# A change to a kernel

A Trainium2 kernel in Tile for eight cores. Each change is traced through the code before it is run; then its result is given, and at the end why.

## The inputs

From the reference program:

~~~python
kernel_name = 'mk_pixart_resid_d1_seqx_r8_bc4d80'
~~~

The reference program's inputs, by name, type and shape, before any split over the cores:

~~~text
x: bfloat16 [16, 128, 128]
ctx_1024: bfloat16 [16, 128, 128]
cond_1024: bfloat16 [16, 128]
L0_xcond_fusion_W: bfloat16 [128, 256]
L0_xcond_fusion_b: bfloat16 [128]
L0_xcond_ln_gamma: bfloat16 [128]
L0_xcond_ln_beta: bfloat16 [128]
L0_ffn_Wq: bfloat16 [128, 128]
L0_ffn_bq: bfloat16 [128]
L0_ffn_Wk: bfloat16 [128, 128]
L0_ffn_bk: bfloat16 [128]
L0_ffn_Wv: bfloat16 [128, 128]
L0_ffn_bv: bfloat16 [128]
L0_ffn_Wo: bfloat16 [128, 128]
L0_ffn_bo: bfloat16 [128]
L0_ffn_router_w: bfloat16 [128, 1]
L0_ffn_router_b: bfloat16 [1]
L0_ffn_W1: bfloat16 [4, 128, 512]
L0_ffn_b1: bfloat16 [4, 512]
L0_ffn_W2: bfloat16 [4, 512, 128]
L0_ffn_b2: bfloat16 [4, 128]
L0_ffn_ln1_g: bfloat16 [128]
L0_ffn_ln1_b: bfloat16 [128]
L0_ffn_ln2_g: bfloat16 [128]
L0_ffn_ln2_b: bfloat16 [128]
~~~

## The kernel

This version passes the check below.

~~~python
import numpy as np
import ml_dtypes
from concourse import mybir
ACT = mybir.ActivationFunctionType
OP = mybir.AluOpType
AX = mybir.AxisListType
BF = mybir.dt.bfloat16
F16 = mybir.dt.float16
F32 = mybir.dt.float32
I32 = mybir.dt.int32
P = 128
EPS = 1e-5
NB = 2
BIG = 1e30
_CORES = ("core_a", "core_b", "hbm")
def input_shard_spec():
    return {"x": (_CORES, None, None)}
R_COND, R_GAM, R_BET, R_FB, R_BV, R_BO, R_RW, R_G1, R_B1, R_B2 = 0, 4, 5, 6, 7, 8, 9, 10, 11, 12
NA, NBV = 6, 7
NV = NA + NBV
def _consts():
    eye = np.eye(P, dtype=np.float32)
    cen = eye - 1.0 / P
    return np.concatenate([eye, cen, -cen], 1).astype(np.float16)
def _consts2():
    t = np.zeros((P, 3 * P), np.float32)
    t[0, 0:P] = 1.0
    for c in range(2):
        t[c, P + c * P:P + (c + 1) * P] = 1.0
    return t.astype(np.float16)
def _masks():
    t = np.zeros((P, 4, P), np.float32)
    for e in range(4):
        t[e, e] = -BIG
    return t.reshape(P, 4 * P).astype(ml_dtypes.bfloat16)
def _chunksel():
    t = np.zeros((P, 4, P), np.float32)
    for c in range(4):
        t[32 + c, c] = 1.0
    return t.reshape(P, 4 * P).astype(ml_dtypes.bfloat16)
def _consts32():
    t = np.zeros((P, 8), np.float32)
    for p in range(P):
        t[p, (p % 64) // 16] = 1.0
    t[:4, 4] = [0, 1, 2, 3]
    return t
HOPS = {"PA": 197, "PD": 197, "DP": 176, "AP": 163, "AD": 152, "DA": 152, "DD": 127, "AA": 127, "AG": 61, "DG": 68,
        "GD": 70, "GA": 70, "GP": 110, "PP": 0, "GG": 60, "PG": 150}
class Sched:
    def __init__(self):
        self.free = {}
        self.events = {}
        self.fill = lambda gap: None
    def run(self, gens, starts, prio):
        live = []
        for i, g in enumerate(gens):
            s = [starts[i], None, g, prio[i], None]
            if self.advance(s):
                live.append(s)
        while live:
            ready = [s for s in live if s[1][0] != "W" or s[1][1] in self.events]
            again = False
            for s in ready:
                if s[1][0] == "W":
                    s[0] = max(s[0], self.events[s[1][1]])
                    if not self.advance(s):
                        live.remove(s)
                    again = True
            if again:
                continue
            s = min(ready, key=lambda s: max(s[0], self.free.get(s[1][0], 0)) + s[3])
            eng, dur = s[1]
            st = max(s[0], self.free.get(eng, 0))
            if eng == "P":
                self.fill(st - self.free.get(eng, 0))
            self.free[eng] = st + dur
            s[0], s[4] = st + dur, eng
            if not self.advance(s):
                live.remove(s)
            if eng == "P":
                self.fill(None)
    def advance(self, s):
        try:
            while True:
                y = next(s[2])
                if y[0] == "S":
                    self.events[y[1]] = s[0] + 150
                    continue
                s[1] = y
                if s[4] and y[0] != "W":
                    s[0] += HOPS.get(s[4] + y[0], 110)
                return True
        except StopIteration:
            return False
def kernel(tc, ins, outs):
    nc = tc.nc
    out = outs[0]
    V, S, PE, G = nc.vector, nc.scalar, nc.tensor, nc.gpsimd
    ctab = nc.inline_tensor(_consts(), "ctab")
    ctab2 = nc.inline_tensor(_consts2(), "ctab2")
    ctab32 = nc.inline_tensor(_consts32(), "ctab32")
    cmask = nc.inline_tensor(_masks(), "cmask")
    csel = nc.inline_tensor(_chunksel(), "csel")
    with tc.sbuf_pool(name="w", bufs=1) as wp, tc.sbuf_pool(name="t", bufs=2) as tp, tc.psum_pool(name="ps", bufs=1) as pp:
        def bank(i, name):
            return pp.tile([P, 512], F32, name=name, tag=f"k{i}", bufs=1)
        dz = wp.tile([P, 512], F16, name="dz")
        V.memset(dz[:], 0.0)
        warm = [bank(6, "warm0"), 0]
        def dummy(n):
            if warm[0] is not None:
                PE.matmul(warm[0][:, 0:n], lhsT=dz[:, 0:P], rhs=dz[:, 0:n], start=True, stop=True)
        def fill(gap):
            if gap is None:
                dummy(P)
            elif gap > 250:
                for _ in range(min(int(gap * 0.6 / 107), 24)):
                    dummy(P)
        x_t = wp.tile([P, NB, P], BF, name="x_t")
        nc.sync.dma_start(out=x_t[:], in_=ins["x"].rearrange("b s h -> s b h"))
        cc = wp.tile([P, 3 * P], F16, name="cc")
        nc.scalar.dma_start(out=cc[:], in_=ctab[:])
        ident, cen, cneg = (cc[:, i * P:(i + 1) * P] for i in range(3))
        wctx = wp.tile([P, 4, P], BF, name="wctx")
        nc.sync.dma_start(out=wctx[:], in_=ins["ctx_1024"][0:4].rearrange("l h i -> h l i"))
        vA = wp.tile([NA, P], BF, name="vA")
        vB = wp.tile([NBV, P], BF, name="vB")
        def vload(eng, nm, t, r):
            src = ins[nm]
            src = src[:].unsqueeze(0) if len(src.shape) == 1 else src[:, :].rearrange("a b -> b a")
            eng.dma_start(out=t[r:r + 1, :], in_=src)
        nc.sync.dma_start(out=vA[0:4, :], in_=ins["cond_1024"][0:4, :])
        vload(nc.scalar, "L0_xcond_ln_gamma", vA, R_GAM)
        vload(nc.scalar, "L0_xcond_ln_beta", vA, R_BET)
        S.preload_act_table_set("sigmoid_and_others")
        for i, nm in enumerate(("L0_xcond_fusion_b", "L0_ffn_bv", "L0_ffn_bo", "L0_ffn_router_w", "L0_ffn_ln1_g", "L0_ffn_ln1_b", "L0_ffn_ln2_b")):
            vload(nc.gpsimd if i < 4 else nc.sync, nm, vB, i)
        cc2 = wp.tile([P, 3 * P], F16, name="cc2")
        nc.sync.dma_start(out=cc2[:], in_=ctab2[:])
        onesr, sel2 = cc2[:, 0:P], cc2[:, P:3 * P]
        fw = wp.tile([P, 2, P], BF, name="fw")
        nc.sync.dma_start(out=fw[:], in_=ins["L0_xcond_fusion_W"].rearrange("h (d i) -> h d i", d=2))
        wqkvo = wp.tile([P, 4, P], BF, name="wqkvo")
        for i, nm in ((3, "L0_ffn_Wo"), (0, "L0_ffn_Wq"), (1, "L0_ffn_Wk"), (2, "L0_ffn_Wv")):
            nc.sync.dma_start(out=wqkvo[:, i, :], in_=ins[nm][:, :])
        c32 = wp.tile([P, 8], F32, name="c32")
        nc.sync.dma_start(out=c32[:], in_=ctab32[:])
        qkb = wp.tile([P, 2, 8, 16], BF, name="qkb")
        V.memset(qkb[:], 0.0)
        V.memset(qkb[0:2, 1, :, 8:9], 1.0)
        nc.sync.dma_start(out=qkb[0:2, 0, :, 0:8], in_=ins["L0_ffn_bq"].rearrange("(g h d) -> g h d", g=2, h=8))
        nc.sync.dma_start(out=qkb[0:2, 1, :, 0:8], in_=ins["L0_ffn_bk"].rearrange("(g h d) -> g h d", g=2, h=8))
        rb = wp.tile([4, 1], BF, name="rb")
        nc.sync.dma_start(out=rb[:], in_=ins["L0_ffn_router_b"][:].unsqueeze(0).broadcast_to([4, 1]))
        b1m = wp.tile([P, 4, P], BF, name="b1m")
        nc.sync.dma_start(out=b1m[:].rearrange("p e f -> p (e f)"), in_=cmask[:])
        nc.sync.dma_start(out=b1m[32:36, :, :], in_=ins["L0_ffn_b1"].rearrange("e (c f) -> c e f", c=4))
        nmr = []
        for b in range(NB):
            t = wp.tile([P, 4, P], BF, name=f"nmr{b}")
            nc.sync.dma_start(out=t[:].rearrange("p e f -> p (e f)"), in_=csel[:])
            nmr.append(t)
        b2r = wp.tile([P, P], BF, name="b2r")
        G.memset(b2r[:], 0.0)
        nc.sync.dma_start(out=b2r[0:4, :], in_=ins["L0_ffn_b2"][:, :])
        g2b = wp.tile([P, P], BF, name="g2b")
        nc.sync.dma_start(out=g2b[:], in_=ins["L0_ffn_ln2_g"][:].unsqueeze(0).broadcast_to([P, P]))
        w1 = wp.tile([P, 4, 512], BF, name="w1")
        nc.sync.dma_start(out=w1[:], in_=ins["L0_ffn_W1"].rearrange("e i f -> i e f"))
        w2 = wp.tile([P, 4, 4, P], BF, name="w2")
        nc.sync.dma_start(out=w2[:], in_=ins["L0_ffn_W2"].rearrange("e (c f) h -> f e c h", c=4))
        mhalf = wp.tile([P, 2], F32, name="mhalf")
        G.memset(mhalf[:], -0.5)
        epsc = wp.tile([P, 1], F32, name="epsc")
        G.memset(epsc[:], EPS)
        msched = tc.manual_schedule(engines={mybir.EngineType.PE, mybir.EngineType.Activation, mybir.EngineType.DVE, mybir.EngineType.Pool})
        msched.__enter__()
        for _ in range(7):
            dummy(512)
        mvs = wp.tile([P, NB, 2], F32, name="mvs")
        vex = wp.tile([P, NB], F32, name="vex")
        rsx = wp.tile([P, NB], F32, name="rsx")
        xT = wp.tile([P, NB, P], F16, name="xT")
        xhT = wp.tile([P, NB, P], F16, name="xhT")
        wT = wp.tile([P, 4, P], BF, name="wT")
        vc = wp.tile([P, NV], F32, name="vc")
        vcb = wp.tile([P, NV], BF, name="vcb")
        nub = wp.tile([P, 4], F32, name="nub")
        gam = vc[:, R_GAM:R_GAM + 1]
        betb = vcb[:, R_BET:R_BET + 1]
        wg = wp.tile([P, 3, P], F16, name="wg")
        cg = wp.tile([P, P], F16, name="cg")
        ub = wp.tile([P, 4], F32, name="ub")
        cbr = wp.tile([P, P], F16, name="cbr")
        V.memset(cbr[:], 0.0)
        pw = bank(7, "pw")
        def xln(b):
            st = tp.tile([P, 6], F32, name=f"stx{b}")
            yield "D", 202
            V.bn_stats(out=st[:], in_=x_t[:, b, :])
            yield "D", 75
            V.bn_aggr(out=mvs[:, b, :], in_=st[:])
            yield "D", 69
            V.tensor_scalar(out=vex[:, b:b + 1], in0=mvs[:, b, 1:2], scalar1=EPS, scalar2=None, op0=OP.add)
            yield "G", 505
            G.tensor_tensor(out=rsx[:, b:b + 1], in0=vex[:, b:b + 1], in1=mhalf[:, 0:1], op=OP.pow)
            xh = tp.tile([P, P], F16, name=f"xh{b}")
            yield "D", 223
            V.tensor_scalar(out=xh[:], in0=x_t[:, b, :], scalar1=mvs[:, b, 0:1], scalar2=rsx[:, b:b + 1], op0=OP.subtract, op1=OP.mult)
            pt = bank(2 * b, f"pt{b}")
            yield "P", 110
            PE.matmul(pt[:, 0:P], lhsT=xh[:], rhs=ident, start=True, stop=True)
            yield "D", 198
            V.tensor_copy(out=xhT[:, b, :], in_=pt[:, 0:P])
            yield from layer0(b)
            yield "S", f"gates{b}"
        def prep_w0():
            yield "P", 440
            for l in range(4):
                PE.matmul(pw[:, l * P:(l + 1) * P], lhsT=wctx[:, l, :], rhs=ident, start=True, stop=True)
            yield "A", 158
            S.copy(out=wT[:, 0, :], in_=pw[:, 0:P])
            pv = bank(5, "pv")
            yield "P", 30
            PE.matmul(pv[:, 0:NA], lhsT=vA[:], rhs=ident[0:NA, 0:NA], start=True, stop=True)
            yield "D", 75
            V.tensor_copy(out=vc[:, 0:NA], in_=pv[:, 0:NA])
            yield "D", 69
            V.tensor_scalar(out=nub[:, 0:1], in0=vc[:, 0:1], scalar1=-1.0, scalar2=None, op0=OP.mult)
            yield "D", 69
            V.tensor_copy(out=vcb[:, 0:NA], in_=vc[:, 0:NA])
            yield from prep_gru()
        def prep_vb():
            pv = bank(7, "pv2")
            yield "P", 30
            PE.matmul(pv[:, 0:NBV], lhsT=vB[:], rhs=ident[0:NBV, 0:NBV], start=True, stop=True)
            yield "D", 75
            V.tensor_copy(out=vc[:, NA:NV], in_=pv[:, 0:NBV])
            yield "D", 69
            V.tensor_copy(out=vcb[:, NA:NV], in_=vc[:, NA:NV])
        def prep_gru():
            yield "A", 300
            S.copy(out=wT[:, 1:4, :], in_=pw[:, P:4 * P].rearrange("p (l h) -> p l h", l=3))
            yield "D", 160
            V.tensor_scalar(out=cg[:], in0=cen, scalar1=gam, scalar2=None, op0=OP.mult)
            yield "D", 230
            V.tensor_scalar(out=wg[:], in0=wT[:, 1:4, :], scalar1=gam, scalar2=None, op0=OP.mult)
            pb = bank(7, "pb")
            yield "P", 120
            for l in range(1, 4):
                PE.matmul(pb[:, l:l + 1], lhsT=wT[:, l, :], rhs=betb, start=True, stop=True)
            PE.matmul(pb[0:1, P:2 * P], lhsT=betb, rhs=cen, start=True, stop=True)
            yield "D", 70
            V.tensor_tensor(out=ub[:, 1:4], in0=pb[:, 1:4], in1=vc[:, 1:4], op=OP.add)
            yield "D", 70
            V.tensor_scalar(out=nub[:, 1:4], in0=ub[:, 1:4], scalar1=-1.0, scalar2=None, op0=OP.mult)
            yield "D", 200
            V.tensor_copy(out=cbr[0:1, :], in_=pb[0:1, P:2 * P])
            yield "S", "wgru"
        bankB = {}
        ucount = [0]
        def ubank():
            i = 4 + ucount[0] % 2
            ucount[0] += 1
            return bank(i, f"pu{ucount[0]}")
        hcrF = {}
        def gates(b, d, l, pu):
            a = tp.tile([P, P], F32, name=f"a{b}{d}", tag=f"a{b}{d}")
            ac = tp.tile([P, P], F32, name=f"ac{b}{d}", tag=f"ac{b}{d}")
            th = tp.tile([P, P], F32, name=f"th{b}{d}", tag=f"th{b}{d}")
            nb_ = tp.tile([P, P], F32, name=f"nb{b}{d}", tag=f"nb{b}{d}")
            yield "A", 251
            S.activation(out=a[:], in_=pu[:, 0:P], func=ACT.Sigmoid, bias=nub[:, l:l + 1], scale=-1.0)
            yield "A", 251
            S.activation(out=th[:], in_=pu[:, 0:P], func=ACT.Tanh, bias=ub[:, l:l + 1] if l else vc[:, 0:1], scale=1.0)
            yield "D", 135
            V.tensor_scalar(out=ac[:], in0=a[:], scalar1=1e-8, scalar2=None, op0=OP.max)
            yield "D", 202
            V.scalar_tensor_tensor(out=nb_[:], in0=a[:], scalar=1.0, in1=th[:], op0=OP.subtract, op1=OP.mult)
            return ac, nb_
        def after(b, d, l, ac, nb_, hprev):
            g = 2 * b + d
            h = tp.tile([P, P], F16, name=f"h{b}{d}", tag=f"h{b}{d}")
            rv = slice(None, None, -1) if d else slice(None)
            pB = bankB[g]
            if l > 0:
                yield "P", 220
                PE.matmul(pB[:, 0:P], lhsT=hprev[:], rhs=cg[:], start=True, stop=False)
                PE.matmul(pB[:, 0:P], lhsT=onesr, rhs=cbr[:], start=False, stop=False)
            yield "D", 316
            V.tensor_tensor_scan(out=h[:, rv], data0=ac[:, rv], data1=nb_[:, rv], initial=0.0, op0=OP.mult, op1=OP.add)
            yield "P", 110
            PE.matmul(pB[:, 0:P], lhsT=h[:], rhs=cneg, start=(l == 0), stop=True)
            jk = tp.tile([P, P + 1], BF, name=f"jk{b}{d}", tag=f"jk{b}{d}")
            ve = tp.tile([P, 1], F32, name=f"ve{b}{d}", tag=f"ve{b}{d}")
            r = tp.tile([P, 1], F32, name=f"r{b}{d}", tag=f"r{b}{d}")
            yield "A", 251
            S.activation(out=jk[:], in_=pB[:, 0:P + 1], func=ACT.Square, scale=P ** -0.5, accum_out=ve[:])
            yield "G", 505
            G.tensor_tensor(out=r[:], in0=ve[:], in1=mhalf[:, 0:1], op=OP.pow)
            ht = tp.tile([P, P], F16, name=f"ht{b}{d}", tag=f"ht{b}{d}")
            yield "D", 258
            V.tensor_scalar(out=ht[:], in0=pB[:, 0:P], scalar1=r[:], scalar2=None, op0=OP.mult)
            yield "P", 110
            PE.matmul(pB[:, 2 * P:3 * P], lhsT=ht[:], rhs=ident, start=True, stop=True)
            hn = tp.tile([P, P], F16, name=f"hcr{b}{d}", tag=f"hcr{b}{d}")
            yield "A", 158
            S.copy(out=hn[:], in_=pB[:, 2 * P:3 * P])
            return hn
        shared0 = {}
        def layer0(b):
            pu = ubank()
            yield "P", 110
            PE.matmul(pu[:, 0:P], lhsT=wT[:, 0, :], rhs=xhT[:, b, :], start=True, stop=True)
            shared0[b] = yield from gates(b, 0, 0, pu)
        def stream(b, d):
            g = 2 * b + d
            yield "W", f"gates{b}"
            yield "W", "wgru"
            if g not in bankB:
                bankB[g] = bank(g, f"pB{g}")
                V.memset(bankB[g][:, P:P + 1], float(np.sqrt(P * EPS)))
            hn = yield from after(b, d, 0, *shared0[b], None)
            for l in range(1, 4):
                pu = ubank()
                yield "P", 110
                PE.matmul(pu[:, 0:P], lhsT=wg[:, l - 1, :], rhs=hn[:], start=True, stop=True)
                ac, nb_ = yield from gates(b, d, l, pu)
                hn = yield from after(b, d, l, ac, nb_, hn)
            hcrF[g] = hn
            yield "S", f"h{g}"
        fT = wp.tile([P, 2, P], BF, name="fT")
        fgt = wp.tile([P, 2, P], F16, name="fgt")
        fgc = wp.tile([P, 2, P], F16, name="fgc")
        fcol = wp.tile([P, 1], F16, name="fcol")
        woT = wp.tile([P, P], BF, name="woT")
        woc = wp.tile([P, P], F16, name="woc")
        rows = wp.tile([P, 3, P], F16, name="rows")
        G.memset(rows[:], 0.0)
        wpad = wp.tile([P, 2, 16, 16], BF, name="wpad")
        rb32 = wp.tile([4, 1], F32, name="rb32")
        nmx, va, mks = [], [], []
        for b in range(NB):
            mks.append(wp.tile([P, P], BF, name=f"mk{b}"))
            G.memset(mks[b][:], 0.0)
            nmx.append(wp.tile([P, 2, 8, 16], BF, name=f"nmx{b}"))
            va.append(wp.tile([P, 16, 9], BF, name=f"va{b}"))
        def prep_late():
            pf = bank(7, "pf")
            yield "P", 640
            for d in range(2):
                PE.matmul(pf[:, d * P:(d + 1) * P], lhsT=fw[:, d, :], rhs=ident, start=True, stop=True)
                PE.matmul(pf[:, (2 + d) * P:(3 + d) * P], lhsT=fw[:, d, :], rhs=cen, start=True, stop=True)
            yield "A", 264
            S.copy(out=fT[:], in_=pf[:, 0:2 * P].rearrange("p (d h) -> p d h", d=2))
            yield "A", 358
            S.activation(out=fgc[:], in_=pf[:, 2 * P:4 * P].rearrange("p (d h) -> p d h", d=2), func=ACT.Copy, scale=gam)
            yield "D", 200
            V.tensor_scalar(out=fgt[:], in0=fT[:], scalar1=gam, scalar2=None, op0=OP.mult)
            pf2 = bank(7, "pf2")
            yield "P", 200
            PE.matmul(pf2[:, 0:P], lhsT=wqkvo[:, 3, :], rhs=ident, start=True, stop=True)
            for d in range(2):
                PE.matmul(pf2[:, P:P + 1], lhsT=fT[:, d, :], rhs=betb, start=(d == 0), stop=(d == 1))
            yield "D", 70
            V.tensor_tensor(out=fcol[:], in0=pf2[:, P:P + 1], in1=vc[:, R_FB:R_FB + 1], op=OP.add)
            yield "A", 158
            S.copy(out=woT[:], in_=pf2[:, 0:P])
            pr = bank(7, "pr")
            yield "P", 110
            PE.matmul(pr[:, 0:P], lhsT=woT[:], rhs=cen, start=True, stop=True)
            yield "A", 158
            S.copy(out=woc[:], in_=pr[:, 0:P])
            yield "P", 700
            PE.matmul(pr[0:1, P:2 * P], lhsT=fcol[:], rhs=cen, start=True, stop=True)
            PE.matmul(pr[0:1, 2 * P:3 * P], lhsT=fcol[:], rhs=ident, start=True, stop=False)
            PE.matmul(pr[0:1, 2 * P:3 * P], lhsT=vcb[:, R_B2:R_B2 + 1], rhs=ident, start=False, stop=True)
            PE.matmul(pr[0:1, 3 * P:4 * P], lhsT=vcb[:, R_BO:R_BO + 1], rhs=cen, start=True, stop=False)
            PE.matmul(pr[0:1, 3 * P:4 * P], lhsT=vcb[:, R_BV:R_BV + 1], rhs=woc[:], start=False, stop=True)
            yield "A", 400
            S.copy(out=rows[0:1].rearrange("p c h -> p (c h)"), in_=pr[0:1, P:4 * P])
            yield "S", "late"
        def prep_pool():
            yield "G", 500
            G.memset(wpad[:], 0.0)
            for i in range(2):
                yield "G", 230
                G.tensor_copy(out=wpad[:, i, :, 0:8], in_=wqkvo[:, i, :].rearrange("p (h d) -> p h d", d=8))
            for b in range(NB):
                yield "G", 300
                G.memset(nmx[b][:], 0.0)
                G.memset(va[b][:, :, 8:9], 1.0)
            yield "G", 100
            G.tensor_copy(out=rb32[:], in_=rb[:])
        def xtrans(b):
            pt = bank(7, f"ptx{b}")
            yield "P", 110
            PE.matmul(pt[:, 0:P], lhsT=x_t[:, b, :], rhs=ident, start=True, stop=True)
            yield "A", 158
            S.copy(out=xT[:, b, :], in_=pt[:, 0:P])
        def chain(*gens):
            for g in gens:
                yield from g
        scount = [0]
        table = []
        def sbank():
            units = (4, 5, 7, 6) if scount[0] < 24 else (4, 5, 7)
            i = units[scount[0] % len(units)]
            scount[0] += 1
            if i == 6:
                warm[0] = None
            elif scount[0] == 25:
                warm[0] = bank(6, "warm1")
            return bank(i, f"ss{scount[0]}")
        ys = [wp.tile([P, P], BF, name=f"y{b}") for b in range(NB)]
        every = [wp.tile([P, 8, P], BF, name=f"every{b}") for b in range(NB)]
        sc = 8 ** -0.5
        def rsq(b, nm, var):
            l = tp.tile([P, 1], F32, name=f"l{nm}{b}")
            r = tp.tile([P, 1], F32, name=f"r{nm}{b}")
            yield "A", 94
            S.activation(out=l[:], in_=var, func=ACT.Ln, bias=epsc[:], scale=1.0)
            yield "A", 94
            S.activation(out=r[:], in_=l[:], func=ACT.Exp, scale=-0.5)
            return r
        def lnorm(b, nm, ps):
            jk = tp.tile([P, P], BF, name=f"j{nm}{b}")
            ve = tp.tile([P, 1], F32, name=f"v{nm}{b}")
            yield "A", 251
            S.activation(out=jk[:], in_=ps, func=ACT.Square, scale=P ** -0.5, accum_out=ve[:])
            r = yield from rsq(b, nm, ve[:])
            t = tp.tile([P, P], F16, name=f"n{nm}{b}")
            yield "D", 258
            V.tensor_scalar(out=t[:], in0=ps, scalar1=r[:], scalar2=None, op0=OP.mult)
            return t
        def post(b):
            po_i, sm_i = 2 * b, 2 * b + 1
            yield "W", "late"
            yield "W", f"h{2 * b}"
            yield "W", f"h{2 * b + 1}"
            h0, h1 = hcrF[2 * b], hcrF[2 * b + 1]
            p2 = bankB[2 * b]
            yield "P", 440
            PE.matmul(p2[:, 0:P], lhsT=xT[:, b, :], rhs=cen, start=True, stop=False)
            PE.matmul(p2[:, 0:P], lhsT=onesr, rhs=rows[:, 0, :], start=False, stop=False)
            PE.matmul(p2[:, 0:P], lhsT=h0[:], rhs=fgc[:, 0, :], start=False, stop=False)
            PE.matmul(p2[:, 0:P], lhsT=h1[:], rhs=fgc[:, 1, :], start=False, stop=True)
            jk = tp.tile([P, P + 1], BF, name=f"jkf{b}")
            ve = tp.tile([P, 1], F32, name=f"vef{b}")
            rf = tp.tile([P, 1], F32, name=f"rf{b}")
            s16 = tp.tile([P, P], F16, name=f"s16{b}")
            yield "A", 251
            S.activation(out=jk[:], in_=p2[:, 0:P + 1], func=ACT.Square, scale=P ** -0.5, accum_out=ve[:])
            yield "G", 505
            G.tensor_tensor(out=rf[:], in0=ve[:], in1=mhalf[:, 0:1], op=OP.pow)
            yield "D", 258
            V.tensor_scalar(out=s16[:], in0=p2[:, 0:P], scalar1=rf[:], scalar2=None, op0=OP.mult)
            p1 = bank(sm_i, f"p1{b}")
            yield "P", 110
            PE.matmul(p2[:, 2 * P:3 * P], lhsT=s16[:], rhs=ident, start=True, stop=True)
            srcT = tp.tile([P, P], F16, name=f"srcT{b}")
            yield "D", 198
            V.tensor_copy(out=srcT[:], in_=p2[:, 2 * P:3 * P])
            pq = sbank()
            pk2 = sbank()
            qp = tp.tile([P, 2, P], BF, name=f"qp{b}")
            qp2 = tp.tile([P, 2, P], BF, name=f"qq{b}")
            kp = tp.tile([P, 2, P], BF, name=f"kp{b}")
            for i, pj in ((1, pk2), (0, pq)):
                yield "P", 430
                PE.matmul(pj[:, 0:2 * P], lhsT=qkb[:, i].rearrange("p h d -> p (h d)"), rhs=sel2, start=True, stop=False)
                for g in range(2):
                    PE.matmul(pj[:, g * P:(g + 1) * P], lhsT=wpad[:, i, 8 * g:8 * g + 8, :].rearrange("p h d -> p (h d)"),
                              rhs=srcT[:], start=False, stop=(g == 1))
            km = tp.tile([P, 4, 2, P], BF, name=f"km{b}")
            k3 = pk2[:, 0:2 * P].rearrange("p (g s) -> p g s", g=2)
            yield "D", 331
            V.tensor_copy(out=kp[:], in_=k3)
            yield "A", 264
            S.copy(out=qp[:].rearrange("p g s -> p (g s)"), in_=pq[:, 0:2 * P])
            for i in range(2):
                yield "D", 196
                V.tensor_scalar(out=km[:, i], in0=kp[:], scalar1=c32[:, i:i + 1], scalar2=None, op0=OP.mult)
            for i in range(2, 4):
                yield "A", 400
                S.activation(out=km[:, i], in_=kp[:], func=ACT.Copy, scale=c32[:, i:i + 1])
            yield "P", 650
            PE.matmul(p1[:, 0:P], lhsT=xT[:, b, :], rhs=ident, start=True, stop=False)
            PE.matmul(p1[:, 0:P], lhsT=onesr, rhs=rows[:, 1, :], start=False, stop=False)
            PE.matmul(p1[:, 0:P], lhsT=h0[:], rhs=fgt[:, 0, :], start=False, stop=False)
            PE.matmul(p1[:, 0:P], lhsT=h1[:], rhs=fgt[:, 1, :], start=False, stop=True)
            PE.matmul(p1[:, P:2 * P], lhsT=srcT[:], rhs=wqkvo[:, 2, :], start=True, stop=True)
            x1b = tp.tile([P, P], F32, name=f"x1b{b}")
            po = bank(po_i, f"po{b}")
            for g in range(2):
                for hf in range(2):
                    sl = slice(64 * hf, 64 * hf + 64)
                    s1 = sbank()
                    yield "P", 300
                    PE.matmul(s1[:], lhsT=qp[sl, g, :], rhs=km[sl, :, g, :], start=True, stop=True)
                    yield "D", 600
                    V.tensor_reduce(out=nmx[b][:, g, 4 * hf:4 * hf + 4, 8], in_=s1[:].rearrange("p (h k) -> p h k", k=P), axis=AX.X, op=OP.max, negate=True)
                if g == 0:
                    yield "A", 158
                    S.copy(out=va[b][:, :, 0:8], in_=p1[:, P:2 * P].rearrange("p (h d) -> p h d", d=8))
                    yield "A", 158
                    S.copy(out=x1b[:], in_=p1[:, 0:P])
                ptm = bank(sm_i, f"ptm{b}")
                yield "P", 110
                PE.matmul(ptm[:, 0:P], lhsT=nmx[b][:, g].rearrange("p h d -> p (h d)"), rhs=ident, start=True, stop=True)
                yield "D", 263
                V.tensor_tensor(out=qp2[:, g, :], in0=ptm[:, 0:P], in1=qp[:, g, :], op=OP.add)
                s2 = [sbank(), sbank()]
                yield "P", 430
                for h in range(4):
                    for hf in range(2):
                        sl = slice(64 * hf, 64 * hf + 64)
                        PE.matmul(s2[hf][:, h * P:(h + 1) * P], lhsT=km[sl, h, g, :], rhs=qp2[sl, g, :], start=True, stop=True)
                for hf in range(2):
                    pr = tp.tile([P, 512], F16, name=f"pr{b}{hf}")
                    yield "A", 520
                    if not table:
                        table.append(S.preload_act_table_set("natural_log_exp_and_others"))
                    S.activation(out=pr[:], in_=s2[hf][:], func=ACT.Exp, scale=sc)
                    yield "P", 120
                    for h in range(4):
                        hh = 8 * g + 4 * hf + h
                        PE.matmul(po[:, hh * 9:hh * 9 + 9], lhsT=pr[:, h * P:(h + 1) * P], rhs=va[b][:, hh, :], start=True, stop=True)
            po3 = po[:, 0:144].rearrange("p (h d) -> p h d", d=9)
            ri = tp.tile([P, 16, 1], F32, name=f"ri{b}")
            yield "D", 175
            V.reciprocal(out=ri[:], in_=po3[:, :, 8:9])
            at = tp.tile([P, P], F16, name=f"at{b}")
            yield "D", 198
            V.tensor_tensor(out=at[:].rearrange("p (h d) -> p h d", d=8), in0=po3[:, :, 0:8], in1=ri[:].broadcast_to([P, 16, 8]), op=OP.mult)
            p3 = bank(sm_i, f"p3{b}")
            yield "P", 110
            PE.matmul(p3[:, 0:P], lhsT=at[:], rhs=ident, start=True, stop=True)
            aT = tp.tile([P, P], F16, name=f"aT{b}")
            yield "A", 158
            S.copy(out=aT[:], in_=p3[:, 0:P])
            yield "P", 330
            PE.matmul(p3[:, P:2 * P], lhsT=srcT[:], rhs=ident, start=True, stop=False)
            PE.matmul(p3[:, P:2 * P], lhsT=onesr, rhs=rows[:, 2, :], start=False, stop=False)
            PE.matmul(p3[:, P:2 * P], lhsT=aT[:], rhs=woc[:], start=False, stop=True)
            t16 = yield from lnorm(b, "g", p3[:, P:2 * P])
            yield "P", 110
            PE.matmul(p3[:, 2 * P:3 * P], lhsT=t16[:], rhs=ident, start=True, stop=True)
            x3 = tp.tile([P, P], F16, name=f"x3{b}")
            yield "D", 256
            V.tensor_scalar(out=x3[:], in0=p3[:, 2 * P:3 * P], scalar1=vc[:, R_G1:R_G1 + 1], scalar2=vc[:, R_B1:R_B1 + 1], op0=OP.mult, op1=OP.add)
            yield "P", 110
            PE.matmul(p3[0:4, 3 * P:4 * P], lhsT=vcb[:, R_RW:R_RW + 1].broadcast_to([P, 4]), rhs=x3[:], start=True, stop=True)
            pkk = p3[0:4, 3 * P:4 * P]
            ki = tp.tile([4, P], I32, name=f"ki{b}")
            yield "D", 198
            V.tensor_scalar(out=ki[:], in0=pkk, scalar1=rb32[:], scalar2=None, op0=OP.add)
            gt = tp.tile([4, P], F32, name=f"gt{b}")
            yield "D", 260
            V.scalar_tensor_tensor(out=gt[:], in0=pkk, scalar=rb32[:], in1=ki[:], op0=OP.add, op1=OP.is_lt)
            kf = tp.tile([4, P], I32, name=f"kf{b}")
            yield "D", 202
            V.tensor_tensor(out=kf[:], in0=ki[:], in1=gt[:], op=OP.subtract)
            ke = tp.tile([4, P], I32, name=f"ke{b}")
            yield "D", 135
            V.tensor_scalar(out=ke[:], in0=kf[:], scalar1=3, scalar2=None, op0=OP.bitwise_and)
            yield "D", 340
            V.tensor_scalar(out=nmr[b][0:4], in0=ke[:].unsqueeze(1).broadcast_to([4, 4, P]), scalar1=c32[0:4, 4:5], scalar2=None, op0=OP.not_equal)
            mk = mks[b]
            yield "G", 500
            G.tensor_scalar(out=mk[0:4, :], in0=nmr[b][0:4, 0, :], scalar1=-1.0, scalar2=1.0, op0=OP.mult, op1=OP.add)
            pz = bank(po_i, f"pz{b}")
            hT = tp.tile([P, 4, 4, P], BF, name=f"hT{b}")
            for e in range(4):
                pe_ = sbank()
                yield "P", 640
                for c in range(4):
                    PE.matmul(pe_[:, c * P:(c + 1) * P], lhsT=w1[:, e, c * P:(c + 1) * P], rhs=x3[:], start=(c == 0), stop=False)
                PE.matmul(pe_[:], lhsT=b1m[:, e, :], rhs=nmr[b][:].rearrange("p c s -> p (c s)"), start=False, stop=True)
                o = hT[:, e].rearrange("p c s -> p (c s)")
                if (e + b) % 2 == 0:
                    yield "A", 478
                    S.activation(out=o, in_=pe_[:], func=ACT.Relu)
                else:
                    yield "D", 598
                    V.tensor_scalar(out=o, in0=pe_[:], scalar1=0.0, scalar2=None, op0=OP.max)
            yield "P", 1900
            PE.matmul(pz[:, 0:P], lhsT=x3[:], rhs=ident, start=True, stop=False)
            PE.matmul(pz[:, 0:P], lhsT=mk[:], rhs=b2r[:], start=False, stop=False)
            for e in range(4):
                for c in range(4):
                    PE.matmul(pz[:, 0:P], lhsT=hT[:, e, c, :], rhs=w2[:, e, c, :], start=False, stop=(e == 3 and c == 3))
            st = tp.tile([P, 6], F32, name=f"st{b}")
            mv = tp.tile([P, 2], F32, name=f"mv{b}")
            yield "D", 202
            V.bn_stats(out=st[:], in_=pz[:, 0:P])
            yield "D", 75
            V.bn_aggr(out=mv[:], in_=st[:])
            z1 = tp.tile([P, P], F32, name=f"z1{b}")
            yield "D", 256
            V.scalar_tensor_tensor(out=z1[:], in0=pz[:, 0:P], scalar=mv[:, 0:1], in1=g2b[:], op0=OP.subtract, op1=OP.mult)
            rs = yield from rsq(b, "z", mv[:, 1:2])
            yield "D", 256
            V.scalar_tensor_tensor(out=ys[b][:], in0=z1[:], scalar=rs[:], in1=x1b[:], op0=OP.mult, op1=OP.add)
            yield "G", 1500
            with tc.collective(replica_groups=[list(range(8))], shared_outs=[every[b][:]], sems=1) as c:
                (recv,) = c.sems
                inc = c.remote_dma_broadcast_einops(every[b][:], ys[b][:], remote_sem=recv, repeat="R p f -> S p R f")
                c.wait_inc(recv, inc, acquire=[every[b][:]])
            nc.sync.dma_start(out=out.rearrange("(r b) s h -> b s r h", b=NB)[b], in_=every[b][:])
        sched = Sched()
        sched.fill = fill
        sched.run([xln(0), xln(1), prep_w0(), stream(0, 0), stream(0, 1), stream(1, 0), stream(1, 1),
                   chain(xtrans(0), xtrans(1), prep_vb(), prep_late()), prep_pool(), post(0), post(1)],
                  [0, 0, 800, 0, 0, 0, 0, 4500, 4500, 0, 0], [0, 50, 100, 0, 0, 150, 150, 100, 300, 0, 100])
        msched.__exit__(None, None, None)
~~~

## The check

Each version is built for the chip and then run in the instruction-level simulator with its race detector on. The run must end, and the outputs must be finite and agree with the reference within bounds. A version can fail by a data race, a semaphore race, a deadlock, NaN or inf, wrong values, a read of memory that it has not written, or a refusal by the build. The simulator fills memory that was never written with NaN and refuses most reads of bytes that still belong to an earlier tile. Tile gives a tile its slot at its first write; tiles of one tag take their slots in the order in which the code first writes them, while other ready work may be reordered; a deadlock over slots is found when the kernel is built.

## Change 1, to the kernel above

~~~diff
--- before.py
+++ after.py
@@ -404,13 +404,11 @@
         scount = [0]
         table = []
         def sbank():
-            units = (4, 5, 7, 6) if scount[0] < 24 else (4, 5, 7)
+            units = (4, 5, 7, 6) if scount[0] < 20 else (4, 5, 7)
             i = units[scount[0] % len(units)]
             scount[0] += 1
             if i == 6:
                 warm[0] = None
-            elif scount[0] == 25:
-                warm[0] = bank(6, "warm1")
             return bank(i, f"ss{scount[0]}")
         ys = [wp.tile([P, P], BF, name=f"y{b}") for b in range(NB)]
         every = [wp.tile([P, 8, P], BF, name=f"every{b}") for b in range(NB)]
@@ -461,13 +459,16 @@
             srcT = tp.tile([P, P], F16, name=f"srcT{b}")
             yield "D", 198
             V.tensor_copy(out=srcT[:], in_=p2[:, 2 * P:3 * P])
-            pq = sbank()
-            pk2 = sbank()
             qp = tp.tile([P, 2, P], BF, name=f"qp{b}")
             qp2 = tp.tile([P, 2, P], BF, name=f"qq{b}")
             kp = tp.tile([P, 2, P], BF, name=f"kp{b}")
-            for i, pj in ((1, pk2), (0, pq)):
+            for i in (1, 0):
                 yield "P", 430
+                pj = sbank()
+                if i:
+                    pk2 = pj
+                else:
+                    pq = pj
                 PE.matmul(pj[:, 0:2 * P], lhsT=qkb[:, i].rearrange("p h d -> p (h d)"), rhs=sel2, start=True, stop=False)
                 for g in range(2):
                     PE.matmul(pj[:, g * P:(g + 1) * P], lhsT=wpad[:, i, 8 * g:8 * g + 8, :].rearrange("p h d -> p (h d)"),
@@ -495,8 +496,8 @@
             for g in range(2):
                 for hf in range(2):
                     sl = slice(64 * hf, 64 * hf + 64)
+                    yield "P", 300
                     s1 = sbank()
-                    yield "P", 300
                     PE.matmul(s1[:], lhsT=qp[sl, g, :], rhs=km[sl, :, g, :], start=True, stop=True)
                     yield "D", 600
                     V.tensor_reduce(out=nmx[b][:, g, 4 * hf:4 * hf + 4, 8], in_=s1[:].rearrange("p (h k) -> p h k", k=P), axis=AX.X, op=OP.max, negate=True)
@@ -510,8 +511,8 @@
                 PE.matmul(ptm[:, 0:P], lhsT=nmx[b][:, g].rearrange("p h d -> p (h d)"), rhs=ident, start=True, stop=True)
                 yield "D", 263
                 V.tensor_tensor(out=qp2[:, g, :], in0=ptm[:, 0:P], in1=qp[:, g, :], op=OP.add)
+                yield "P", 430
                 s2 = [sbank(), sbank()]
-                yield "P", 430
                 for h in range(4):
                     for hf in range(2):
                         sl = slice(64 * hf, 64 * hf + 64)
@@ -527,6 +528,8 @@
                         hh = 8 * g + 4 * hf + h
                         PE.matmul(po[:, hh * 9:hh * 9 + 9], lhsT=pr[:, h * P:(h + 1) * P], rhs=va[b][:, hh, :], start=True, stop=True)
             po3 = po[:, 0:144].rearrange("p (h d) -> p h d", d=9)
+            if scount[0] == 20:
+                warm[0] = bank(6, "warm1")
             ri = tp.tile([P, 16, 1], F32, name=f"ri{b}")
             yield "D", 175
             V.reciprocal(out=ri[:], in_=po3[:, :, 8:9])
@@ -572,8 +575,8 @@
             pz = bank(po_i, f"pz{b}")
             hT = tp.tile([P, 4, 4, P], BF, name=f"hT{b}")
             for e in range(4):
+                yield "P", 640
                 pe_ = sbank()
-                yield "P", 640
                 for c in range(4):
                     PE.matmul(pe_[:, c * P:(c + 1) * P], lhsT=w1[:, e, c * P:(c + 1) * P], rhs=x3[:], start=(c == 0), stop=False)
                 PE.matmul(pe_[:], lhsT=b1m[:, e, :], rhs=nmr[b][:].rearrange("p c s -> p (c s)"), start=False, stop=True)
~~~

### Trace

1. The diff, hunk by hunk.
 - `sbank`: the four-bank rotation `(4, 5, 7, 6)` now ends at call 20 instead of 24, and the re-arming of the dummy target (tag `k6`) leaves this function.
 - Q/K projection: `pq` and `pk2` are taken inside the loop after `yield "P", 430`, so `pk2` is taken first.
 - `s1`, the `s2` pair and `pe_`: `sbank()` moves below the yield.
 - After `po3 = ...`: `if scount[0] == 20: warm[0] = bank(6, "warm1")`.
 - No semaphore, shape or operand of an engine instruction is edited.

2. Names in the projection loop. The loop is `for i in (1, 0)`. On trip i=1 `pk2 = pj`, and on trip i=0 `pq = pj`. The readers `k3 = pk2[:, 0:2 * P]` and `S.copy(out=qp..., in_=pq[:, 0:2 * P])` come after both trips. Each tile gets its `start=True` matmul over 256 columns, then two adding matmuls, before either read. By the Trainium skill, `first_mm` clears the bits of the whole bank on the written quadrants; the group on each tile is alone in its bank while open. K bias goes with i=1 as before, so values keep their meaning.

3. Count of calls. One `post` makes 2 (projection) + 2×(2 `s1` + 2 `s2`) = 10 attention calls, then 4 expert calls, so 14. Two posts make 28. The new 20 equals the attention calls of both posts; the expert calls may nevertheless be interleaved with them, since `scount` is shared.

4. Bank sequence by hand. Calls 0,1,2,3 give banks 4,5,7,6. Calls 16..19 give 4,5,7,6. Call 20 uses `20 % 3 = 2`, bank 7; 21 gives 4, 22 gives 5, 23 gives 7, and the last, 27, gives `27 % 3 = 0`, bank 4. The seam is new: bank 7 returns after two calls (18, then 20). In the old code the seam was call 24 on bank 4, last used at call 20.

5. Does moving `sbank()` below the yield hurt? Previously a bank was numbered when a generator asked for PE, and the other post could write first. Now the number is drawn in the same `advance` that emits the matmul, so rotation order is PE trace order. `warm[0] = None` also happens in the step that writes bank 6. `self.fill(st - ...)` runs before `advance`, so its dummies precede the write in bank 6, and `fill(None)` after it finds `None`. No dummy is put between the matmuls and the reader of a bank 6 score tile. This part tightens the order.

6. Can call 20 hang on call 18 in bank 7? Suppose 18 and 19 are the last `s2` pair of post 1 and call 20 is expert 0 of post 0. PE waits for `S.activation(out=pr..., in_=s2[0])`. That Exp depends only on matmuls already on PE. A cycle needs an Activation instruction placed ahead of the Exp that needs PE work behind call 20, such as the Relu of expert 0. `Sched.run` takes the least start plus priority. The Exp becomes ready 163 after the pair ends (+100 priority), whereas the Relu comes 640 + 163 after the expert matmuls start, later still. The Exp is therefore traced first. If 18 and 19 are both `s1` or expert tiles, their readers (tensor_reduce, Relu or max) also follow their writes directly.

7. Three banks after call 20. Each post holds at most one expert tile, because `pe_` is read by its Relu or max before the next trip's `sbank()`. If post 0 reaches its experts before post 1 ends attention, post 1 holds two `s2` tiles and post 0 one: three tiles for three banks, with readers that do not need later PE work of their own generator. In particular the second Exp does not read `po`, and its `pr{b}{hf}` tag has two slots.

8. The dummy target. Bank 6 belongs to calls 3, 7, 11, 15, 19 and never to a call from 20 on. A new `warm1` at `po3` must wait for the reader of call 19.
 - Post 1 arrives at 20, post 0 past its attention: both posts' Exps are already traced, so the first dummy only waits on earlier work.
 - Count is below 20 at post 0: nothing is armed.
 - Count is above 20 at post 1 because post 0 took expert banks: the test is false, `warm[0]` remains `None`, and `dummy` emits nothing. Only warmth is lost, since no instruction reads a warm tile.

9. Remaining case: post 0 arrives with the count already 20, post 1 having written its last `s2` pair but not traced its second Exp. The next dummy makes PE wait for that Exp. Is there an Activation instruction in between that needs later PE work? Post 0's `S.copy(out=aT...)` needs the `p3` transpose behind the dummy. From `po3` it is about 176+175+127+198+176+110+163, roughly 1125, away. The second Exp is about 163+520+197+120+163, plus 100 for priority, roughly 1263 after the pair ends. The order inverts only if the pair ends within about the last 140 units before post 0's final `po` matmul, with Activation otherwise idle. The window is narrow at most, and the offset of the two posts is not worked out here. Post 0's own second Exp precedes its `po3`.

10. Twice at 20? Both posts could meet the test if no expert has started. That creates a second tile under tag `k6`; the dummies of the first are complete groups with `start=True, stop=True` and no reader, so its slot frees on their completion, and the second tile's first dummy is later on PE.

11. Sharing with the `pu` tiles on banks 4 and 5 and the prep tiles on bank 7. `yield "W", "late"` puts every bank 7 prep tile ahead of any score tile. For 4 and 5, stream 1's `pu` tiles may be live when post 0 starts; their two gate activations are ready as soon as the matmul is done, and the tag's slot order supplies the wait. PE writes and reads of one bank are thereby ordered between tiles, which closes the collision the Trainium skill warns about for one bank and quadrant.

12. Weighing. Values, operands and space are unaltered, and bank numbering now follows PE order. The riskiest new access is the first dummy into `warm1` after `po3`; the usual path is closed by the test `scount[0] == 20` being met after the Exps of the post that made call 19. The only doubt left is the narrow slot cycle of step 9. The forecast is a pass, with a deadlock as the main alternative.

Verdict before the run: it passes the check (chance of passing: 79 in 100).

### Result

The version passed the check.

## Why change 1 passed

A near version deadlocked:

~~~text
concourse.bass_interp.DeadlockException: Deadlock detected!
Tile ss19_1037 (needed by I-1050, InstMatmult from kernel.py::578) is waiting for a slot of tag 'k7' of pool 'ps' (bufs=1); all of that tag's slots are held by ss21_1040.
If the tiles on a line above must be live at the same time, raise bufs= for their tag or give some of them another tag.
Core 0, ins I-1051, InstMatmult from kernel.py::578 deadlocked waiting for instruction I-1050, InstMatmult from kernel.py::578 to start in instruction I-1051
Core 0, ins I-1052, InstMatmult from kernel.py::578 deadlocked waiting for instruction I-1051, InstMatmult from kernel.py::578 to start in instruction I-1052
[cut]
~~~

From that version to this one:

~~~diff
--- before.py
+++ after.py
@@ -460,11 +460,14 @@
             yield "D", 198
             V.tensor_copy(out=srcT[:], in_=p2[:, 2 * P:3 * P])
-            pq = sbank()
-            pk2 = sbank()
             qp = tp.tile([P, 2, P], BF, name=f"qp{b}")
             qp2 = tp.tile([P, 2, P], BF, name=f"qq{b}")
             kp = tp.tile([P, 2, P], BF, name=f"kp{b}")
-            for i, pj in ((1, pk2), (0, pq)):
+            for i in (1, 0):
                 yield "P", 430
+                pj = sbank()
+                if i:
+                    pk2 = pj
+                else:
+                    pq = pj
                 PE.matmul(pj[:, 0:2 * P], lhsT=qkb[:, i].rearrange("p h d -> p (h d)"), rhs=sel2, start=True, stop=False)
                 for g in range(2):
@@ -494,6 +497,6 @@
                 for hf in range(2):
                     sl = slice(64 * hf, 64 * hf + 64)
+                    yield "P", 300
                     s1 = sbank()
-                    yield "P", 300
                     PE.matmul(s1[:], lhsT=qp[sl, g, :], rhs=km[sl, :, g, :], start=True, stop=True)
                     yield "D", 600
@@ -509,6 +512,6 @@
                 yield "D", 263
                 V.tensor_tensor(out=qp2[:, g, :], in0=ptm[:, 0:P], in1=qp[:, g, :], op=OP.add)
+                yield "P", 430
                 s2 = [sbank(), sbank()]
-                yield "P", 430
                 for h in range(4):
                     for hf in range(2):
@@ -573,6 +576,6 @@
             hT = tp.tile([P, 4, 4, P], BF, name=f"hT{b}")
             for e in range(4):
+                yield "P", 640
                 pe_ = sbank()
-                yield "P", 640
                 for c in range(4):
                     PE.matmul(pe_[:, c * P:(c + 1) * P], lhsT=w1[:, e, c * P:(c + 1) * P], rhs=x3[:], start=(c == 0), stop=False)
~~~

The weakest place is the shortened rotation. With `scount[0] < 20`, call 18 is bank 7 and call 20 is bank 7 again (20 % 3 = 2), only two calls apart. Names are taken after the increment, so `ss19` is call 18 and `ss21` is call 20, as the message's tag `k7` confirms.

The failing matmul at 578 is the expert one, counted from the near version's printed hunk. There `pe_ = sbank()` stood before `yield "P", 640`: post parked with bank 7 already numbered, while other work drew call 20 and wrote first. `ss19` then waited for `ss21`. The message does not say what kept `ss21` unreleased. Likely it was the second tile of an `s2` pair, whose Exp was traced on Activation behind the Relu that needs `ss19`.

Here `yield "P", 640` precedes `pe_ = sbank()`, and the pair is likewise drawn after `yield "P", 430`. Numbers are drawn in the order PE writes. An expert on call 20 then waits for call 18, written earlier; if that is `s2[0]`, its reader is the first Exp.

The original kernel drew early too, but `< 24` kept four banks: call 20 was bank 4, and bank 7 returned at 22. The deciding rule comes from the stated slot rule (a tile takes its slot at first write) and the message.

On a chip. No chip run of this version is shown, and a pass in the simulator leaves that open.

The trace in hindsight. Step 5 decided it: "rotation order is PE trace order"; step 6 tested the two-call seam that the near version died on.

Step 6 is false in "ready 163 after the pair ends" and "640 + 163": `HOPS["PA"]` is 197, so 197 and 837; its order stands.

Step 9 is false in "176+175+127+198+176+110+163, roughly 1125": with PD and PA both 197 it is 1180. Its "roughly 1263" is 197+520+163+120+197+100 = 1297, so the difference is 117, not about 140.

Step 11 credits too much to `yield "W", "late"`: of the bank 7 prep tiles, `pw` and `pb` come ahead through "wgru", which the streams wait for before they signal the `h` events. Its conclusion stands.

The pass settles step 9's doubt for this schedule only; other offsets of the two posts are not run. Step 6's Exp-before-Relu order and step 9's offset rest on estimated durations.

To carry over. When a shared bank rotation is shortened and interleaved generators draw from it, check that each draw stands after the yield that orders its first write, and recount how many calls separate two uses of one bank at the seam.
